# A change to a kernel

A Trainium2 kernel in raw Bass. Each change is traced through the code before it is run; then its result is given, and at the end why.

## The inputs

From the reference program:

~~~python
kernel_name = 'mk_gnn_resnorm_d1_gnn_r8_6c7342'
_drawn_inputs = setup_inputs
def setup_inputs(seed: int=0):
    np.random.seed(seed)
    _w = jnp.asarray
    def _rec_inputs():
        import jax
        import jax.numpy as jnp
        _gk = jax.random.key(seed)
        x = -0.0005121 + 1.001 * jax.random.normal(jax.random.fold_in(_gk, 1), (12500, 64), jnp.float32)
        _s = jax.random.randint(jax.random.fold_in(_gk, 2), (100000,), 0, 12500, jnp.int32)
        _d = jax.random.randint(jax.random.fold_in(_gk, 3), (100000,), 0, 12500, jnp.int32)
        _loop = jnp.arange(12500, dtype=jnp.int32)
        src = jnp.concatenate([_s, _d, _loop])
        dst = jnp.concatenate([_d, _s, _loop])
        _o = jnp.argsort(dst, stable=True)
        src = src[_o]
        dst = dst[_o]
        edge_attr_32 = 0.000216709 + 1.00012 * jax.random.normal(jax.random.fold_in(_gk, 12), (212500, 32), jnp.float32)
        return (x, src, dst, edge_attr_32)
    x, src, dst, edge_attr_32 = _rec_inputs()
    def _L0_gnn_setup():
        import jax, jax.numpy as jnp
        import numpy as np
        N_NODES = 6250
        N_EDGES = 100000
        D_NODE = 64
        D_EDGE = 32
        D_HID = 128
        def _mlp(x, W1, b1, W2, b2):
            return jax.nn.relu(x @ W1 + b1) @ W2 + b2
        key = jax.random.key(seed)
        ks = jax.random.split(key, 12)
        inp = {'nodes': jax.random.normal(ks[0], (N_NODES, D_NODE), dtype=jnp.float32), 'row': jax.random.randint(ks[1], (N_EDGES,), 0, N_NODES, dtype=jnp.int32), 'col': jax.random.randint(ks[2], (N_EDGES,), 0, N_NODES, dtype=jnp.int32), 'edge_features': jax.random.normal(ks[3], (N_EDGES, D_EDGE), dtype=jnp.float32)}
        d_in_msg = 2 * D_NODE + D_EDGE
        inp['mW1'] = jax.random.normal(ks[4], (d_in_msg, D_HID), dtype=jnp.float32) / np.sqrt(d_in_msg)
        inp['mb1'] = jnp.zeros((D_HID,), dtype=jnp.float32)
        inp['mW2'] = jax.random.normal(ks[5], (D_HID, D_NODE), dtype=jnp.float32) / np.sqrt(D_HID)
        inp['mb2'] = jnp.zeros((D_NODE,), dtype=jnp.float32)
        d_in_upd = 2 * D_NODE
        inp['uW1'] = jax.random.normal(ks[6], (d_in_upd, D_HID), dtype=jnp.float32) / np.sqrt(d_in_upd)
        inp['ub1'] = jnp.zeros((D_HID,), dtype=jnp.float32)
        inp['uW2'] = jax.random.normal(ks[7], (D_HID, D_NODE), dtype=jnp.float32) / np.sqrt(D_HID)
        inp['ub2'] = jnp.zeros((D_NODE,), dtype=jnp.float32)
        return inp
    _L0_gnn_all = _L0_gnn_setup()
    _L0_gnn_in = {k: v for k, v in _L0_gnn_all.items() if k in ('mW1', 'mb1', 'mW2', 'mb2', 'uW1', 'ub1', 'uW2', 'ub2')}
    del _L0_gnn_all
    return {'x': x, 'src': src, 'dst': dst, 'edge_attr_32': edge_attr_32, 'L0_gnn_mW1': _L0_gnn_in['mW1'], 'L0_gnn_mb1': _L0_gnn_in['mb1'], 'L0_gnn_mW2': _L0_gnn_in['mW2'], 'L0_gnn_mb2': _L0_gnn_in['mb2'], 'L0_gnn_uW1': _L0_gnn_in['uW1'], 'L0_gnn_ub1': _L0_gnn_in['ub1'], 'L0_gnn_uW2': _L0_gnn_in['uW2'], 'L0_gnn_ub2': _L0_gnn_in['ub2']}
def setup_inputs(seed=0):
    import zlib
    import numpy as np
    out = dict(_drawn_inputs(seed))
    spreads = {'L0_gnn_mb1': (0.0, 0.1),
     'L0_gnn_mb2': (0.0, 0.1),
     'L0_gnn_ub1': (0.0, 0.437),
     'L0_gnn_ub2': (0.0, 0.358)}
    factors = {}
    for name, (base, spread) in spreads.items():
        noise = np.random.default_rng([zlib.crc32(name.encode()), seed]).standard_normal(out[name].shape)
        drawn = base * np.exp(spread * noise) if base else spread * noise
        out[name] = jnp.asarray(drawn.astype(out[name].dtype))
    for name, factor in factors.items():
        out[name] = (out[name] * factor).astype(out[name].dtype)
    return out
~~~

## The kernel

This version passes the check below. Parts that the changes do not touch are left out, as marked.

~~~python
from contextlib import ExitStack
import concourse.bass as bass
from concourse import mybir
F32 = mybir.dt.float32
I32 = mybir.dt.int32
ALU = mybir.AluOpType
ACT = mybir.ActivationFunctionType
AX_X = mybir.AxisListType.X
P = 128
N, E = 12500, 212500
D, DE, H = 64, 32, 128
EPS = 1e-5
TILES = 4
GE = TILES * P
PT = 2 * TILES
PW = PT * P
NG = -(-E // GE)
PAIRS = -(-E // PW)
SLOTS = 4
ITERS = PAIRS // SLOTS
LAST_PAIR = PAIRS - 1
LAST_COUNT = E - LAST_PAIR * PW
TAIL = LAST_COUNT - GE
ET = -(-E // P)
WIN = P - DE
WMAX = N - WIN
NC = 256
NP = NC // 2
CHUNKS = N // NC
LAST = (N - CHUNKS * NC) // 2
LAG = 6
ENDS = CHUNKS + 1 - (ITERS - LAG)
NEAR_END = PAIRS - 3
XC = PT * P
XN = N // XC
XLAST = (N - XN * XC) // 4
XL = 2
TABLE = [(q, P if q < XN else XLAST) for q in range(XN + 1)]
RAW = 5
FIRST = RAW + 1
PREP = 3
DFIRST = 6 * SLOTS
SI, SR = LAST_PAIR // 3, 3
ZEROS_ACT = (1, 3)
ZEROS_DVE = (0, 2, 4, 5, 6)
Q_FITS = 7
Q_WEIGHTS = 8
Q_DST = 4
Q_PAIRS = 9
X_AFTER = {1: 4, 3: 5, 5: 6}
CLEAR = 4096
AHEAD, UPD, Y, CENTER, SQUARES, SCALE, STORE, PUT = -1, 0, 1, 2, 3, 4, 5, 6
STAGES = ((AHEAD, UPD), (Y,), (CENTER, SQUARES), (SCALE, PUT))
GR = H + 1
SUM_ROWS = -(-(N + P) // P) * P
assert SLOTS < RAW < 2 * SLOTS and sorted(ZEROS_ACT + ZEROS_DVE) == list(range(-(-(XN + 1) // XL)))
assert PAIRS == SLOTS * ITERS == SI * SR + 1 and 0 < TAIL < P and LAST <= NP == P and len(STAGES) == SLOTS
assert N == 2 * (CHUNKS * NP + LAST) and N == 4 * (XN * 2 * P + XLAST) and ENDS == 3
def gnn_kernel(nc, x, xT, srcT, dst, dstT, edgeT, mW1, mb1, mW2T, mb2, uW1, ub1, uW2, ub2, out):
    table_src = nc.dram_tensor("table_src", (N, H), F32, kind="Internal").ap()
    table_dst = nc.dram_tensor("table_dst", (N, H), F32, kind="Internal").ap()
    sums_d = nc.dram_tensor("sums_d", (SUM_ROWS, GR), F32, kind="Internal").ap()
    with ExitStack() as ctx:
        def sb(name, shape, dt=F32):
            return ctx.enter_context(nc.sbuf_tensor(name, shape, dt))
        def pb(name, shape):
            return ctx.enter_context(nc.psum_tensor(name, shape, F32))
        def sem(name):
            return ctx.enter_context(nc.semaphore(name))
# ... lines 70 to 75 left out
        idx = sb("idx", [P, SLOTS, PT], I32)
# ... lines 77 to 82 left out
        xwin = sb("xwin", [D + 1, SLOTS, WIN])
# ... lines 84 to 88 left out
        iota = sb("iota", [P, WIN])
        ones = sb("ones", [P, P])
        w_src = sb("w_src", [P, H])
        w_dst = sb("w_dst", [D + 1, H])
        mw2t = sb("mw2t", [D, H])
        mb2c = sb("mb2c", [D, D + 1])
        uw1b = sb("uw1b", [D, H])
        w_agg = sb("w_agg", [H, H])
        w_x = sb("w_x", [D + 1, H])
        ub1c = sb("ub1c", [H, 1])
        uw2 = sb("uw2", [H, D])
        ub2r = sb("ub2r", [1, D])
# ... lines 101 to 134 left out
        g_col_b = lhs[:, 0, GE:GE + P]
        g_spare, g_dcol, g_again, g_to = (deg[:, i:i + 1] for i in range(4))
        mb1b = onehot[:, 0, 0:H]
        g_isrc, g_idst, g_iout = (idx[:, 0, i:i + 1] for i in range(3))
        ps_pre = [pb(f"ps_pre{i}", [P, PW]) for i in range(2)]
        ps_sum = [pb(f"ps_sum{i}", [P, GE]) for i in range(2)]
        ps_win = pb("ps_win", [P, GE])
        ps_node = pb("ps_node", [P, GE])
        ps_turn = [ps_pre[1], ps_node]
        ps_ends = [ps_node[:, :], ps_pre[0][:, 0:GE], ps_pre[0][:, GE:PW]]
        weights_in = sem("weights_in")
        mb1_in = sem("mb1_in")
        node_w_in = sem("node_w_in")
        edge_w_in = sem("edge_w_in")
        w_dst_in = sem("w_dst_in")
# ... lines 150 to 170 left out
        idx_rest_in = sem("idx_rest_in")
        idx_made = sem("idx_made")
# ... lines 173 to 189 left out
        added = sem("added")
# ... lines 191 to 222 left out
        block = ctx.enter_context(nc.Block())
        def after(eng, s, value):
            if not isinstance(value, int) or value > 0:
                eng.wait_ge(s, value)
        def let(eng):
            eng.sem_inc(passed, 1)
        def cols(start, count):
            return slice(start, start + count) if isinstance(start, int) else bass.ds(start, count)
        def pair(it, k, back=0):
            it, k = it + (k - back) // SLOTS, (k - back) % SLOTS
            p = it * SLOTS + k
            return None if isinstance(p, int) and not 0 <= p < PAIRS else (p, it, k)
        def is_last(p):
            return isinstance(p, int) and p == LAST_PAIR
        def hot(k, j, m):
            return onehot[0:m, k, j * WIN:(j + 1) * WIN]
        def parts(p):
            return ((0, TILES, P), (TILES, 1, TAIL)) if is_last(p) else ((0, PT, P),)
        def tiles_of(p):
            return [(first + j, m) for first, t, m in parts(p) for j in range(t)]
        def count_of(p):
            return LAST_COUNT if is_last(p) else PW
        def steps_for_pre(p):
            return 0 if isinstance(p, int) and p < 0 else p + 2 if is_raw(p) else p
        def steps_for_sum(p):
            return 0 if isinstance(p, int) and p < 0 else p + 3
        def steps_for_window(p):
            return p - 2
        def pairs(eng, step, node, tail):
            for it in range(2):
                for k in range(SLOTS):
                    step(it, k)
            with eng.Fori(2, LAG) as it:
                for k in range(SLOTS):
                    step(it, k)
            def both(it, c):
                for k in range(SLOTS):
                    step(it, k)
                    for stage in STAGES[k]:
                        node(c, stage, NP)
            with eng.Fori(LAG, ITERS - 1) as it:
                both(it, it - LAG)
            def end(i, stage):
                c = ITERS - LAG + i
                node(c, stage, NP if c < CHUNKS else LAST, i)
            for i in range(ENDS):
                if i:
                    end(i, AHEAD)
            both(ITERS - 1, ITERS - 1 - LAG)
            end(0, AHEAD)
            end(0, UPD)
            tail(0)
            end(0, Y)
            end(0, CENTER)
            tail(1)
            end(1, UPD)
            end(0, SQUARES)
            tail(2)
            end(1, Y)
            end(0, SCALE)
            end(0, PUT)
            tail(3)
            end(1, CENTER)
            end(1, SQUARES)
            tail(4)
            end(2, UPD)
            end(1, SCALE)
            end(2, Y)
            end(1, PUT)
            end(2, CENTER)
            end(2, SQUARES)
            end(2, SCALE)
            end(2, PUT)
        def is_raw(p):
            return isinstance(p, int) and p < RAW
        def raw(r, j):
            return hid[:, r, j * D:(j + 1) * D] if r < SLOTS else raw_x[:, r - SLOTS, j, :]
        def got(it, k, t):
            first = (RAW + (k - RAW) % SLOTS) // SLOTS
            return (it - first) * (16 * PT) + 16 * t
        def src_by_tile(p, k, j, m):
            ap = idx_all[0:m, p * PT + j:p * PT + j + 1] if isinstance(p, int) else idx[0:m, k, j:j + 1]
            return bass.IndirectOffsetOnAxis(ap=ap, axis=0)
        HALVES = (slice(0, DFIRST * PT), slice(DFIRST * PT, NG * TILES))
        def free(c, slot):
            return c - slot if isinstance(c, int) else c
        def all_nodes(eng, node):
            for k in range(UPD, STORE + 1):
                node(0, k, NP)
            with eng.Fori(1, CHUNKS) as c:
                for k in range(UPD, STORE + 1):
                    node(c, k, NP)
            for k in range(UPD, STORE + 1):
                node(CHUNKS, k, LAST)
        def tiles(eng, tile):
            tile(0, P)
            with eng.Fori(1, ET - 1) as t:
                tile(t, P)
            tile(ET - 1, E - (ET - 1) * P)
        def blocks(eng, part):
            part(0, P)
            with eng.Fori(1, N // P) as b:
                part(b, P)
            part(N // P, N % P)
        def stored(eng, phase):
            for k in range(SLOTS):
                eng.wait_ge(rows_stored[phase][k], 16 * sum(q % SLOTS == k for q, _ in TABLE))
        def load_x(eng, i):
            at = slice(i * XL * XC, min((i + 1) * XL * XC, N))
            eng.dma_start(xdeg[0:D, at], xT[:, at]).then_inc(x_in[i], 16)
        def store_rows(eng, phase, q, m):
            eng.wait_ge(rows_out[phase], q + 1)
            if m == P:
                to = (table_src, table_dst)[phase][q * XC:(q + 1) * XC, :].rearrange("(j p) h -> p j h", j=PT)
                of = rows[phase][:, q % SLOTS, :].rearrange("p (j h) -> p j h", j=PT)
            else:
                to = (table_src, table_dst)[phase][q * XC:q * XC + 4 * m, :].rearrange("(p j) h -> p (j h)", j=4)
                of = rows[phase][0:m, q % SLOTS, 0:4 * H]
            eng.dma_start(to, of).then_inc(rows_stored[phase][q % SLOTS], 16)
        @block.sync
        def _(sp):
            def load_dst(half):
                at = HALVES[half]
                sp.dma_start(dst_i[:, at], dstT[:, at]).then_inc(dst_in[half], 16)
            def load_pair(p, it, k):
                count = count_of(p)
                after(sp, pe_steps, steps_for_pre(p - SLOTS))
                sp.dma_start(lhs[WIN:P, k, 0:count], edgeT[:, cols(p * PW, count)]).then_inc(edge_in[k], 16)
                here = dst[cols(p * PW, count)].rearrange("(a n) -> a n", a=1)
                sp.dma_start(dst_t[0:WIN, k, 0:count], here.broadcast_to([WIN, count])).then_inc(dst_b_in[k], 16)
            def load_window(p, it, k):
                if isinstance(p, int) and SLOTS <= p < SLOTS + PREP:
                    sp.wait_ge(first_wins, 1)
                elif not (isinstance(p, int) and p < SLOTS):
                    sp.wait_ge(pe_steps, steps_for_window(p - SLOTS))
                start = sp.value_load(start_i[0:1, cols(p, 1)], min_val=0, max_val=WMAX)
                sp.dma_start(xwin[0:D, k, :], xT[:, bass.ds(start, WIN)]).then_inc(win_in[k], 16)
            sp.dma_start(idx_all[:, 0:FIRST * PT], srcT[:, 0:FIRST * PT]).then_inc(idx_first_in, 16)
            load_x(sp, 0)
            whole = SI // 16 * 16
            by_three = dst[0:SI * SR * PW].rearrange("(p r n) -> p r n", p=SI, r=SR)
            sp.dma_start(dst_s[0:whole, :, :], by_three[0:whole, :, :]).then_inc(stats_in, 16)
            sp.dma_start(dst_s[whole:SI, :, :], by_three[whole:SI, :, :]).then_inc(stats_in, 16)
            sp.dma_start(dst_x[:, :], dst[E - LAST_COUNT:E].rearrange("(a n) -> a n", a=1)).then_inc(stats_in, 16)
            load_x(sp, 1)
            edge_w = mW1[2 * D:, :].rearrange("p (a h) -> p a h", a=1).broadcast_to([DE, SLOTS, H])
            small = [(rhs[WIN:P, :, :], edge_w, edge_w_in)] + [(to, a, node_w_in) for to, a in (
                (mw2t[:, :], mW2T), (mb2c[:, D:D + 1], mb2), (uw1b[:, :], uW1[D:, :]), (w_x[0:D, :], uW1[0:D, :]),
                (ub1c[:, :], ub1), (uw2[:, :], uW2), (ub2r[:, :], ub2))]
            for q, m in TABLE:
                store_rows(sp, 0, q, m)
                if q == Q_DST:
                    load_dst(0)
                    sp.dma_start(w_dst[0:D, :], mW1[D:2 * D, :]).then_inc(w_dst_in, 16)
                    sp.dma_start(w_dst[D:D + 1, :], mb1).then_inc(w_dst_in, 16)
                if q == Q_PAIRS:
                    sp.wait_ge(starts_ready, 1)
                    for p in range(PREP):
                        load_pair(p, 0, p)
                        load_window(p, 0, p)
                    load_window(PREP, 0, PREP)
                    sp.dma_start(idx_all[:, FIRST * PT:], srcT[:, FIRST * PT:]).then_inc(idx_rest_in, 16)
                if q < len(small):
                    sp.dma_start(small[q][0], small[q][1]).then_inc(small[q][2], 16)
            sp.wait_ge(fits_ready, 1)
            fit = sp.value_load(fits[0:1, 0:1], min_val=0, max_val=1)
            def step(it, k):
                if isinstance(it, int) and (it, k) == (0, 1):
                    load_dst(1)
                if pair(it, k, -SLOTS):
                    load_window(*pair(it, k, -SLOTS))
                if pair(it, k, -PREP):
                    load_pair(*pair(it, k, -PREP))
            def node(c, k, m, i=0):
                if k in (STORE, AHEAD):
                    if i == 0:
                        after(sp, y_made, free(c, i))
                    sp.dma_start(xrow[0:m, i, :, :], x[cols(c * NC, 2 * m), :].rearrange("(p j) f -> p j f", j=2)).then_inc(xrow_in[i], 16)
            with sp.If(fit == 1):
                pairs(sp, step, node, lambda i: None)
                for i in range(ENDS):
                    sp.wait_ge(out_stored[i], 16 if i else 16 * (ITERS - LAG + 1))
            with sp.Else():
                for p in range(PREP):
                    sp.wait_ge(edge_in[p], 16)
                    sp.wait_ge(dst_b_in[p], 16)
                    sp.wait_ge(win_in[p], 16)
                sp.wait_ge(win_in[PREP], 16)
                sp.wait_ge(idx_rest_in, 16)
                sp.wait_ge(onehot_made, 2)
                sp.wait_ge(lhs_made, 2)
                sp.dma_start(mb1b, mb1.broadcast_to([P, H])).then_inc(mb1_in, 16)
                sp.wait_ge(g_zero, 1)
                sp.dma_start(sums_d.rearrange("(r p) g -> p r g", p=P),
                             g_new.rearrange("p (a g) -> p a g", a=1).broadcast_to([P, SUM_ROWS // P, GR])).then_inc(g_cleared, 16)
                def load(t, m):
                    if isinstance(t, int) and t == 0:
# ... lines 420 to 429 left out
                def back(b, m):
                    after(sp, g_turn, b)
                    sp.dma_start(g_old[0:m, :], sums_d[cols(b * P, m), :]).then_inc(g_back, 16)
# ... lines 433 to 436 left out
        def _(pool):
            def then(n, ins):
                ins.then_inc(consts, 1)
                pool.wait_ge(consts, n)
            then(1, nc.gpsimd.memset(ones[:, :], 1.0))
            then(2, nc.gpsimd.memset(ident[:, :], 1.0))
# ... lines 443 to 453 left out
            then(10, nc.gpsimd.memset(bound[:, NEAR_END:PAIRS], float(NC * CHUNKS)))
            pool.wait_ge(idx_first_in, 16)
            for r in range(RAW):
                for j in range(PT):
                    pool.indirect_dma_start(raw(r, j), None, x, src_by_tile(r, r % SLOTS, j, P)).then_inc(raw_got[r], 16)
            pool.wait_ge(fits_ready, 1)
            fit = pool.value_load(fits[0:1, 0:1], min_val=0, max_val=1)
            stored(pool, 0)
            def step(it, k):
                p, it, k = pair(it, k)
                if is_raw(p):
                    return
                if not (isinstance(p, int) and p < 2 * SLOTS):
                    pool.wait_ge(hsum_made, p - SLOTS + 1)
                if not isinstance(p, int):
                    pool.wait_ge(idx_made, p - 2 * SLOTS + 1)
                let(pool)
                for j, m in tiles_of(p):
                    to = gathered_tail if m == TAIL else gathered[k]
                    pool.indirect_dma_start(gath[0:m, k, j * H:(j + 1) * H], None, table_src, src_by_tile(p, k, j, m)).then_inc(to, 16)
            with pool.If(fit == 1):
                pool.wait_ge(idx_rest_in, 16)
                pairs(pool, step, lambda *chunk: None, lambda i: None)
            with pool.Else():
                stored(pool, 1)
                pool.wait_ge(lhs_made, 2)
                for p in range(PREP):
                    pool.wait_ge(edge_in[p], 16)
                    pool.wait_ge(dst_b_in[p], 16)
                nc.gpsimd.memset(g_less, 1.0).then_inc(memsets, 1)
                pool.wait_ge(memsets, 1)
                nc.gpsimd.affine_select(out=g_less, in_=g_less, compare_op=ALU.is_gt, fill=0.0, base=0,
                                        pattern=[[-1, P]], channel_multiplier=1).then_inc(g_consts, 1)
                nc.gpsimd.iota(g_spare, [[0, 1]], base=N, channel_multiplier=1,
                               allow_small_or_imprecise_dtypes=True).then_inc(g_consts, 1)
                pool.wait_ge(g_cleared, 16)
                def tile(t, m):
                    pool.wait_ge(g_isrc_in, t * 16 + 16)
                    pool.wait_ge(g_idst_in, t * 16 + 16)
                    after(pool, g_put, t * 16)
                    let(pool)
                    for got, table, ix, done in ((g_src, table_src, g_isrc, g_src_got), (g_dst, table_dst, g_idst, g_dst_got),
                                                 (g_old, sums_d, g_idst, g_old_got)):
                        pool.indirect_dma_start(got[0:m, :], None, table,
                                                bass.IndirectOffsetOnAxis(ap=ix[0:m, :], axis=0)).then_inc(done, 16)
                    pool.wait_ge(g_done, t + 1)
                    let(pool)
                    pool.indirect_dma_start(sums_d, bass.IndirectOffsetOnAxis(ap=g_iout[0:m, :], axis=0),
                                            g_new[0:m, :], None).then_inc(g_put, 16)
                tiles(pool, tile)
        @block.tensor
        def _(pe):
            pe.wait_ge(weights_in, 16)
            def window(p, it, k):
                pe.wait_ge(win_in[k], it * 16 + 16)
                pe.wait_ge(edge_w_in, 16)
                if not (isinstance(p, int) and p < PREP):
                    pe.wait_ge(rhs_made, p)
                return nc.tensor.matmul(ps_win[0:WIN, k * P:(k + 1) * P], xwin[:, k, :], w_dst[:, :], start=True, stop=True)
            def turn_raw(p):
                pe.wait_ge(raw_got[p], 16 * PT)
                after(pe, hid_made, p - 1)
                for j in range(PT):
                    mm = nc.tensor.transpose(ps_pre[p % 2][0:D, j * P:(j + 1) * P], raw(p, j), ident[:, :])
                mm.then_inc(raw_turned, 1)
            zeroed = {i: (xdeg_zero_act, n + 1) for n, i in enumerate(ZEROS_ACT)}
            zeroed |= {i: (xdeg_zero_dve, n + 2) for n, i in enumerate(ZEROS_DVE)}
            def make_rows(phase, q, m):
                kk, w = ((P, w_src), (D, w_dst))[phase]
                pe.wait_ge(x_in[q // XL], 16)
                pe.wait_ge(*zeroed[q // XL])
                after(pe, rows_out[phase], q - 1)
                for j in range(PT if m == P else 4):
                    of = slice(q * XC + j * P, q * XC + (j + 1) * P) if m == P else slice(q * XC + j, q * XC + 4 * m, 4)
                    mm = nc.tensor.matmul(ps_pre[q % 2][0:m, j * H:(j + 1) * H], xdeg[0:kk, of], w[0:kk, :], start=True, stop=True)
                mm.then_inc(rows_made, 1)
            for q, m in TABLE:
                make_rows(0, q, m)
                if q == Q_FITS:
# ... lines 533 to 538 left out
                    nc.tensor.matmul(ps_sum[0][:, SI * SR:PAIRS], ones[0:1, :], low_x[:, :],
                                     start=True, stop=True).then_inc(bad_summed, 1)
                if q == Q_WEIGHTS:
                    pe.wait_ge(node_w_in, 16 * 7)
                    nc.tensor.matmul(ps_node[:, 0:H], mw2t[:, :], uw1b[:, :], start=True, stop=True)
                    nc.tensor.matmul(ps_node[0:D + 1, H:2 * H], mb2c[:, :], uw1b[:, :], start=True, stop=True).then_inc(node_w, 1)
            pe.wait_ge(fits_ready, 1)
            fit = pe.value_load(fits[0:1, 0:1], min_val=0, max_val=1)
# ... lines 547 to 563 left out
            def summing(p, it, k, part):
                bank = ps_sum[k % 2]
                first, t, m = parts(p)[part]
                pe.wait_ge(hid_made, p + 1 + part)
                pe.wait_ge(onehot_made, p + 1)
                if first == 0:
                    after(pe, added, 2 * (p - 1))
                for j in range(first, first + t):
                    mm = nc.tensor.matmul(bank[:, 0:WIN], hid[0:m, k, j * H:(j + 1) * H], hot(k, j, m),
                                          start=(j == 0), stop=(m == TAIL or j == PT - 1))
                if part == len(parts(p)) - 1:
                    mm = nc.tensor.matmul(bank[:, P:P + WIN], deg[0:WIN, k:k + 1].broadcast_to([WIN, P]), ident[0:WIN, 0:WIN],
                                          start=True, stop=True)
                return mm
            def step(it, k):
                before = pair(it, k, 1)
                if before and is_raw(before[0]):
                    turn_raw(before[0])
                if pair(it, k, 2):
                    done = summing(*pair(it, k, 2), 0)
                if before and is_raw(before[0]):
                    pre(*before)
                if pair(it, k, -1) and not is_raw(pair(it, k, -1)[0]):
                    done = pre(*pair(it, k, -1))
                if pair(it, k, -PREP):
                    done = window(*pair(it, k, -PREP))
                done.then_inc(pe_steps, 1)
            def tail(i):
                if i == 0:
                    summing(*pair(ITERS, 0, 2), 0).then_inc(pe_steps, 1)
                if i == 3:
                    summing(*pair(ITERS, 0, 1), 0)
                    summing(*pair(ITERS, 0, 1), 1).then_inc(pe_steps, 1)
            def node(c, k, m, i=0, general=False):
                bank = ps_ends[i]
                if k == UPD:
                    if general:
                        pe.wait_ge(g_copied, 2 * (N // P + 1))
                    else:
                        done = {CHUNKS - 1: NEAR_END, CHUNKS: PAIRS}[c] if isinstance(c, int) and c >= CHUNKS - 1 else (c + (LAG - 1)) * SLOTS
                        pe.wait_ge(added, 2 * done)
                        if i:
                            pe.wait_ge(hsum_made, PAIRS - 1)
                    after(pe, y_made, free(c, i))
                    if isinstance(c, int) or not general:
                        pe.wait_ge(node_w_out, 2)
                    at = cols(c * NC, 2 * m)
                    nc.tensor.matmul(bank[:, 0:2 * m], w_agg[:, :], agg[:, at], start=True, stop=False)
                    nc.tensor.matmul(bank[:, 0:2 * m], w_x[:, :], xdeg[0:D + 1, at], start=False, stop=True).then_inc(upd_pre, 1)
                if k == Y:
                    pe.wait_ge(upd_made, c + 1)
                    for j in range(2):
                        to = bank[0:m, 2 * P + j * D:2 * P + (j + 1) * D]
                        nc.tensor.matmul(to, upd[:, i, j:2 * m:2], uw2[:, :], start=True, stop=False)
                        mm = nc.tensor.matmul(to, ones[0:1, 0:m], ub2r[:, 0:D], start=False, stop=True)
                    mm.then_inc(y_pre, 1)
            with pe.If(fit == 1):
# ... lines 621 to 623 left out
                mm.then_inc(first_wins, 1)
                pe.wait_ge(rows_out[0], len(TABLE))
                pairs(pe, step, node, tail)
            with pe.Else():
                pe.wait_ge(rows_out[0], len(TABLE))
                pe.wait_ge(w_dst_in, 32)
                for q, m in TABLE:
                    make_rows(1, q, m)
                def tile(t, m):
                    pe.wait_ge(g_e_in, t * 16 + 16)
                    pe.wait_ge(g_col, t + 1)
                    nc.tensor.matmul(ps_pre[0][0:m, 0:H], g_e[:, 0:m], g_w, start=True, stop=True)
                    nc.tensor.transpose(ps_turn[0][0:m, 0:m], g_col_b[0:m, 0:m], ident[0:m, 0:m]).then_inc(g_mm, 1)
                    pe.wait_ge(g_ready, t + 1)
                    nc.tensor.matmul(ps_sum[0][0:m, 0:GR], g_same[0:m, 0:m], g_h[0:m, :], start=True, stop=True).then_inc(g_comb, 1)
                tiles(pe, tile)
                def part(b, m):
                    pe.wait_ge(g_back, b * 16 + 16)
                    after(pe, g_copied, 2 * b)
                    nc.tensor.transpose(ps_turn[0][:, 0:m], g_old[0:m, 0:H], ident[0:m, 0:m])
                    nc.tensor.transpose(ps_turn[1][0:D + 1, 0:m], g_old[0:m, GR - D - 1:GR], ident[0:m, 0:m]).then_inc(g_turn, 1)
                blocks(pe, part)
                all_nodes(pe, lambda c, k, m: node(c, k, m, 0, True))
        @block.scalar
        def _(act):
            act.dma_start(w_src[0:D, :], mW1[0:D, :]).then_inc(weights_in, 16)
            act.wait_ge(consts, 1)
            def zeros(i):
                to = xdeg[D:P, i * XL * XC:min((i + 1) * XL * XC, N)]
                nc.scalar.activation(to, ones[D:P, 0:1].broadcast_to([P - D, to.shape[1]]), ACT.Copy, scale=0.0).then_inc(xdeg_zero_act, 1)
            for i, x in zip(ZEROS_ACT, (2, 3)):
                load_x(act, x)
                zeros(i)
            def copy_raw(p):
                act.wait_ge(raw_turned, p + 1)
                after(act, raw_pre, p)
                nc.scalar.copy(raw_t[0:D, :], ps_pre[p % 2][0:D, :]).then_inc(raw_copied, 1)
            def copy_window(p, it, k):
                act.wait_ge(first_wins, 1) if isinstance(p, int) and p < PREP else act.wait_ge(pe_steps, steps_for_window(p))
                nc.scalar.copy(rhs[0:WIN, k, :], ps_win[0:WIN, k * P:(k + 1) * P]).then_inc(rhs_made, 1)
            def copy_rows(q, m):
                act.wait_ge(rows_made, q + 1)
                after(act, rows_stored[0][q % SLOTS], q // SLOTS * 16)
                width = XC if m == P else 4 * H
                nc.scalar.copy(rows[0][0:m, q % SLOTS, 0:width], ps_pre[q % 2][0:m, 0:width]).then_inc(rows_out[0], 1)
            for q, m in TABLE:
                copy_rows(q, m)
                if q in X_AFTER:
                    load_x(act, X_AFTER[q])
                if q == Q_WEIGHTS:
                    act.wait_ge(node_w, 1)
                    nc.scalar.copy(w_agg[:, :], ps_node[:, 0:H]).then_inc(node_w_out, 1)
                    nc.scalar.copy(w_x[D:D + 1, :], ps_node[D:D + 1, H:2 * H]).then_inc(node_w_out, 1)
            act.wait_ge(fits_ready, 1)
            fit = act.value_load(fits[0:1, 0:1], min_val=0, max_val=1)
            def relu_raw(p):
                after(act, pe_steps, steps_for_sum(p - SLOTS))
                act.wait_ge(raw_pre, p + 1)
                nc.scalar.activation(hid[:, p % SLOTS, :], ps_pre[p % 2][:, :], ACT.Relu).then_inc(hid_made, 1)
                act.wait_ge(hid_made, p + 1)
                act.sem_inc(hsum_made, 1)
            def relu(p, it, k, part):
                first, t, m = parts(p)[part]
                act.wait_ge(hsum_made, p + 1 + part)
                h = hid[0:m, k, first * H:(first + t) * H]
                nc.scalar.activation(h, h, ACT.Relu).then_inc(hid_made, 1)
            def step(it, k):
                before = pair(it, k, 1)
                if before and is_raw(before[0]):
                    copy_raw(before[0])
                    relu_raw(before[0])
                elif before:
                    relu(*before, 0)
                if pair(it, k, 1 - PREP) and not (isinstance(it, int) and pair(it, k, 1 - PREP)[0] < PREP):
                    copy_window(*pair(it, k, 1 - PREP))
            def tail(i):
                if i in (1, 3):
                    relu(*pair(ITERS, 0, 1), i // 2)
            def node(c, k, m, i=0):
                if k == UPD:
                    act.wait_ge(upd_pre, c + 1)
                    after(act, y_pre, free(c, i))
                    nc.scalar.activation(upd[:, i, 0:2 * m], ps_ends[i][:, 0:2 * m], ACT.Relu, bias=ub1c[:, 0:1]).then_inc(upd_made, 1)
                if k == SQUARES:
                    act.wait_ge(yc_made, c + 1)
                    after(act, yout_made, free(c, i))
                    for j in range(2):
                        nc.scalar.activation(sq[0:m, i, j, :], yc[0:m, i, j, :], ACT.Square,
                                             accum_out=stat[0:m, i, 2, j:j + 1]).then_inc(var_made, 1)
                    act.wait_ge(var_made, 2 * c + 2)
                    nc.scalar.activation(stat[0:m, i, 3, :], stat[0:m, i, 2, :], ACT.Sqrt, bias=eps[0:m, 0:1],
                                         scale=1.0 / D).then_inc(dev_made, 1)
                if k in (STORE, PUT):
                    act.wait_ge(yout_made, c + 1)
                    act.dma_start(out[cols(c * NC, 2 * m), :].rearrange("(p j) f -> p j f", j=2),
                                  yout[0:m, i, :, :]).then_inc(out_stored[i], 16)
# ... lines 720 to 726 left out
                def part(b, m):
                    act.wait_ge(g_turn, b + 1)
                    at = cols(b * P, m)
                    nc.scalar.copy(agg[:, at], ps_turn[0][:, 0:m]).then_inc(g_copied, 1)
                    nc.scalar.copy(xdeg[D:D + 1, at], ps_turn[1][D:D + 1, 0:m]).then_inc(g_copied, 1)
# ... lines 732 to 735 left out
        def _(dve):
            steps = [0]
            def link(ins):
                steps[0] += 1
                ins.then_inc(chain, 1)
                dve.wait_ge(chain, steps[0])
            def zeros(i):
                nc.vector.memset(xdeg[D:P, i * XL * XC:min((i + 1) * XL * XC, N)], 0.0).then_inc(xdeg_zero_dve, 1)
# ... lines 744 to 771 left out
            link(nc.vector.tensor_tensor(latest[:, :], latest[:, :], ps_sum[0][0:1, PAIRS:PAIRS + 1], ALU.add))
            nc.vector.tensor_scalar(fits[:, :], latest[:, :], 0.0, None, ALU.is_equal).then_inc(fits_ready, 1)
            nc.vector.tensor_copy(start_i[:, :], ps_sum[0][0:1, 0:PAIRS])
            link(nc.vector.tensor_copy(start_b[:, :], ps_sum[0][:, 0:PAIRS]))
            def relative(half):
                at = HALVES[half]
                groups_of = slice(at.start // PT, at.stop // PT)
                dve.wait_ge(dst_in[half], 16)
                nc.vector.tensor_copy(dst_rel[:, at], dst_i[:, at]).then_inc(dst_made, 1)
                dve.wait_ge(dst_made, 2 * half + 1)
                by_group = dst_rel[:, at].rearrange("p (s t) -> p s t", t=PT)
                count = groups_of.stop - groups_of.start
                starts = start_b[:, groups_of].rearrange("p (s a) -> p s a", a=1)
                nc.vector.tensor_tensor(by_group, by_group, starts.broadcast_to([P, count, PT]), ALU.subtract).then_inc(dst_made, 1)
                dve.wait_ge(dst_made, 2 * half + 2)
            relative(0)
            link(nc.vector.tensor_scalar(place[:, :], start_b[:, :], lane[:, 0:1], None, ALU.add))
            dve.sem_inc(starts_ready, 1)
            def onehots(p, it, k):
                after(dve, pe_steps, steps_for_sum(p - SLOTS))
                for first, t, m in parts(p):
                    to = onehot[0:m, k, first * WIN:(first + t) * WIN].rearrange("p (t w) -> p t w", t=t)
                    at = dst_rel[0:m, cols(p * PT + first, t)].rearrange("p (t a) -> p t a", a=1)
                    nums = iota[0:m, :].rearrange("p (a w) -> p a w", a=1)
                    ins = nc.vector.tensor_tensor(to, nums.broadcast_to([m, t, WIN]), at.broadcast_to([m, t, WIN]), ALU.is_equal)
                ins.then_inc(onehot_made, 1)
            def turned(p, it, k):
                count = count_of(p)
                dve.wait_ge(dst_b_in[k], it * 16 + 16)
                after(dve, pe_steps, steps_for_sum(p - SLOTS))
                whole = lhs[0:WIN, k, 0:count]
                nc.vector.tensor_scalar(whole, whole.bitcast(I32), place[0:WIN, cols(p, 1)], 0.0, ALU.is_equal,
                                        ALU.add, accum_out=deg[0:WIN, k:k + 1]).then_inc(lhs_made, 1)
            for p in range(2):
                turned(p, 0, p)
# ... lines 807 to 810 left out
            def add_gathered(p, it, k, part):
                first, t, m = parts(p)[part]
                if isinstance(p, int) and p == RAW:
                    dve.wait_ge(hsum_made, RAW)
                dve.wait_ge(pe_steps, steps_for_pre(p))
                dve.wait_ge(gathered_tail, 16) if part else dve.wait_ge(gathered[k], got(it, k, t))
                at = slice(first * H, (first + t) * H)
                nc.vector.tensor_tensor(hid[0:m, k, at], ps_pre[k % 2][0:m, at], gath[0:m, k, at], ALU.add).then_inc(hsum_made, 1)
            ends = {}
            def copy_idx(p, it, k):
                if isinstance(p, int) and p == 2 * SLOTS:
                    dve.wait_ge(idx_rest_in, 16)
                nc.vector.tensor_copy(idx[:, k, :], idx_all[:, cols(p * PT, PT)]).then_inc(idx_made, 1)
            def add_sums(p, it, k):
                dve.wait_ge(pe_steps, steps_for_sum(p))
                after(dve, added, 2 * p)
                if isinstance(p, int) and p in ends:
                    start = ends[p]
                else:
                    start = dve.value_load(start_i[0:1, cols(p, 1)], min_val=0, max_val=WMAX)
                at = bass.ds(start, WIN)
                nc.vector.tensor_tensor(agg[:, at], agg[:, at], ps_sum[k % 2][:, 0:WIN], ALU.add).then_inc(added, 1)
                nc.vector.tensor_tensor(xdeg[D:D + 1, at], xdeg[D:D + 1, at], ps_sum[k % 2][D:D + 1, P:P + WIN],
                                        ALU.add).then_inc(added, 1)
            def step(it, k):
                if isinstance(it, int) and (it, k) == (1, 0):
                    relative(1)
                if isinstance(it, int) and (it, k) == (ITERS - 1, 0):
                    ends[LAST_PAIR] = dve.value_load(start_i[0:1, LAST_PAIR:PAIRS], min_val=0, max_val=WMAX)
                before = pair(it, k, 1)
                if before and not is_raw(before[0]):
                    add_gathered(*before, 0)
                ahead = pair(it, k, 1 - SLOTS)
                if ahead and not (isinstance(it, int) and (ahead[0] < 2 * SLOTS or it == ITERS - 1)):
                    copy_idx(*ahead)
                if not (isinstance(it, int) and pair(it, k)[0] < 2):
                    onehots(*pair(it, k))
                after_this = pair(it, k, -1)
                if after_this and not (isinstance(it, int) and after_this[0] < 2):
                    turned(*after_this)
                if pair(it, k, 3):
                    add_sums(*pair(it, k, 3))
            def tail(i):
                if i == 0:
                    add_sums(*pair(ITERS, 0, 3))
                if i == 1:
                    add_gathered(*pair(ITERS, 0, 1), 0)
                if i == 2:
                    add_sums(*pair(ITERS, 0, 2))
                if i == 3:
                    add_gathered(*pair(ITERS, 0, 1), 1)
                if i == 4:
                    add_sums(*pair(ITERS, 0, 1))
            def node(c, k, m, i=0):
                whole = [m, 2, D]
                if k == CENTER:
                    dve.wait_ge(y_pre, c + 1)
                    dve.wait_ge(xrow_in[i], 16 if i else c * 16 + 16)
                    after(dve, yout_made, free(c, i))
                    nc.vector.tensor_tensor(y[0:m, i, :, :], ps_ends[i][0:m, 2 * P:2 * P + 2 * D].rearrange("p (j f) -> p j f", j=2),
                                            xrow[0:m, i, :, :], ALU.add).then_inc(y_made, 1)
                    dve.wait_ge(y_made, c + 1)
                    nc.vector.tensor_reduce(stat[0:m, i, 1, :], y[0:m, i, :, :], AX_X, ALU.add).then_inc(y_sum, 1)
                    dve.wait_ge(y_sum, c + 1)
                    total = stat[0:m, i, 1, :].rearrange("p (j a) -> p j a", a=1)
                    nc.vector.scalar_tensor_tensor(out=yc[0:m, i, :, :], in0=total.broadcast_to(whole), scalar=-1.0 / D,
                                                   in1=y[0:m, i, :, :], op0=ALU.mult, op1=ALU.add).then_inc(yc_made, 1)
                if k == SCALE:
                    dve.wait_ge(dev_made, c + 1)
                    after(dve, out_stored[i], 0 if i else c * 16)
                    nc.vector.reciprocal(stat[0:m, i, 0, :], stat[0:m, i, 3, :]).then_inc(inv_made, 1)
                    dve.wait_ge(inv_made, c + 1)
                    inv = stat[0:m, i, 0, :].rearrange("p (j a) -> p j a", a=1)
                    nc.vector.tensor_tensor(yout[0:m, i, :, :], yc[0:m, i, :, :], inv.broadcast_to(whole), ALU.mult).then_inc(yout_made, 1)
            dve.wait_ge(cleared, 2)
            dve.wait_ge(node_w_in, 16 * 7)
            with dve.If(fit == 1):
                pairs(dve, step, node, tail)
# ... lines 889 to 906 left out
                    def then(ins, n):
                        ins.then_inc(g_step, 1)
                        dve.wait_ge(g_step, t * 10 + n)
# ... lines 910 to 929 left out
def kernel(**inputs):
# ... lines 931 to 935 left out
    def by_tile(a):
        return _np.pad(a, (0, NG * GE - E)).reshape(NG * TILES, P).T
# ... lines 938 to 946 left out
    for name, a in zip(names, laid):
        a = _np.ascontiguousarray(a)
        arrays[f"in_{name}_dram"] = a
        args.append(nc.dram_tensor(f"in_{name}_dram", a.shape, _mybir.dt.from_np(a.dtype), kind="ExternalInput").ap())
    args.append(nc.dram_tensor("out_0_dram", (N, D), F32, kind="ExternalOutput").ap())
# ... lines 952 to 955 left out
~~~

## The check

Each version is built for the chip and then run in the instruction-level simulator with its race detector on. The run must end, and the outputs must be finite and agree with the reference within bounds. A version can fail by a data race, a semaphore race, a deadlock, NaN or inf, wrong values, a read of memory that it has not written, or a refusal by the build. The simulator fills memory that was never written with NaN and refuses most reads of bytes that still belong to an earlier tile.

## Change 1, to the kernel above

~~~diff
--- before.py
+++ after.py
@@ -36,7 +36,7 @@
 XLAST = (N - XN * XC) // 4
 XL = 2
 TABLE = [(q, P if q < XN else XLAST) for q in range(XN + 1)]
-RAW = 5
+RAW = 6
 FIRST = RAW + 1
 PREP = 3
 DFIRST = 6 * SLOTS
@@ -46,8 +46,8 @@
 Q_FITS = 7
 Q_WEIGHTS = 8
 Q_DST = 4
-Q_PAIRS = 9
-X_AFTER = {1: 4, 3: 5, 5: 6}
+Q_PAIRS = 8
+X_AFTER = {0: 3, 1: 4, 3: 5, 5: 6}
 CLEAR = 4096
 AHEAD, UPD, Y, CENTER, SQUARES, SCALE, STORE, PUT = -1, 0, 1, 2, 3, 4, 5, 6
 STAGES = ((AHEAD, UPD), (Y,), (CENTER, SQUARES), (SCALE, PUT))
@@ -138,8 +138,8 @@
         g_isrc, g_idst, g_iout = (idx[:, 0, i:i + 1] for i in range(3))
         ps_pre = [pb(f"ps_pre{i}", [P, PW]) for i in range(2)]
         ps_sum = [pb(f"ps_sum{i}", [P, GE]) for i in range(2)]
-        ps_win = pb("ps_win", [P, GE])
         ps_node = pb("ps_node", [P, GE])
+        ps_iota = pb("ps_iota", [P, GE])
         ps_turn = [ps_pre[1], ps_node]
         ps_ends = [ps_node[:, :], ps_pre[0][:, 0:GE], ps_pre[0][:, GE:PW]]
         weights_in = sem("weights_in")
@@ -236,6 +236,9 @@
             return isinstance(p, int) and p == LAST_PAIR
         def hot(k, j, m):
             return onehot[0:m, k, j * WIN:(j + 1) * WIN]
+        def win(p, k):
+            at = 2 * P + (p // 2 * P if isinstance(p, int) and p < PREP else 0)
+            return ps_sum[(k + 1) % 2][0:WIN, at:at + P]
         def parts(p):
             return ((0, TILES, P), (TILES, 1, TAIL)) if is_last(p) else ((0, PT, P),)
         def tiles_of(p):
@@ -248,11 +251,11 @@
             return 0 if isinstance(p, int) and p < 0 else p + 3
         def steps_for_window(p):
             return p - 2
-        def pairs(eng, step, node, tail):
-            for it in range(2):
+        def pairs(eng, step, node, tail, peeled=2):
+            for it in range(peeled):
                 for k in range(SLOTS):
                     step(it, k)
-            with eng.Fori(2, LAG) as it:
+            with eng.Fori(peeled, LAG) as it:
                 for k in range(SLOTS):
                     step(it, k)
             def both(it, c):
@@ -272,22 +275,23 @@
             end(0, AHEAD)
             end(0, UPD)
             tail(0)
+            tail(1)
             end(0, Y)
+            end(1, UPD)
+            tail(2)
+            tail(3)
             end(0, CENTER)
-            tail(1)
-            end(1, UPD)
             end(0, SQUARES)
-            tail(2)
+            tail(4)
             end(1, Y)
+            tail(5)
+            end(2, UPD)
             end(0, SCALE)
             end(0, PUT)
-            tail(3)
             end(1, CENTER)
             end(1, SQUARES)
-            tail(4)
-            end(2, UPD)
+            end(2, Y)
             end(1, SCALE)
-            end(2, Y)
             end(1, PUT)
             end(2, CENTER)
             end(2, SQUARES)
@@ -359,16 +363,12 @@
                 sp.dma_start(xwin[0:D, k, :], xT[:, bass.ds(start, WIN)]).then_inc(win_in[k], 16)
             sp.dma_start(idx_all[:, 0:FIRST * PT], srcT[:, 0:FIRST * PT]).then_inc(idx_first_in, 16)
             load_x(sp, 0)
+            load_x(sp, 1)
             whole = SI // 16 * 16
             by_three = dst[0:SI * SR * PW].rearrange("(p r n) -> p r n", p=SI, r=SR)
             sp.dma_start(dst_s[0:whole, :, :], by_three[0:whole, :, :]).then_inc(stats_in, 16)
             sp.dma_start(dst_s[whole:SI, :, :], by_three[whole:SI, :, :]).then_inc(stats_in, 16)
             sp.dma_start(dst_x[:, :], dst[E - LAST_COUNT:E].rearrange("(a n) -> a n", a=1)).then_inc(stats_in, 16)
-            load_x(sp, 1)
-            edge_w = mW1[2 * D:, :].rearrange("p (a h) -> p a h", a=1).broadcast_to([DE, SLOTS, H])
-            small = [(rhs[WIN:P, :, :], edge_w, edge_w_in)] + [(to, a, node_w_in) for to, a in (
-                (mw2t[:, :], mW2T), (mb2c[:, D:D + 1], mb2), (uw1b[:, :], uW1[D:, :]), (w_x[0:D, :], uW1[0:D, :]),
-                (ub1c[:, :], ub1), (uw2[:, :], uW2), (ub2r[:, :], ub2))]
             for q, m in TABLE:
                 store_rows(sp, 0, q, m)
                 if q == Q_DST:
@@ -382,8 +382,6 @@
                         load_window(p, 0, p)
                     load_window(PREP, 0, PREP)
                     sp.dma_start(idx_all[:, FIRST * PT:], srcT[:, FIRST * PT:]).then_inc(idx_rest_in, 16)
-                if q < len(small):
-                    sp.dma_start(small[q][0], small[q][1]).then_inc(small[q][2], 16)
             sp.wait_ge(fits_ready, 1)
             fit = sp.value_load(fits[0:1, 0:1], min_val=0, max_val=1)
             def step(it, k):
@@ -463,17 +461,17 @@
                 p, it, k = pair(it, k)
                 if is_raw(p):
                     return
-                if not (isinstance(p, int) and p < 2 * SLOTS):
+                if not (isinstance(p, int) and p < RAW + SLOTS):
                     pool.wait_ge(hsum_made, p - SLOTS + 1)
                 if not isinstance(p, int):
-                    pool.wait_ge(idx_made, p - 2 * SLOTS + 1)
+                    pool.wait_ge(idx_made, p - 3 * SLOTS + 1)
                 let(pool)
                 for j, m in tiles_of(p):
                     to = gathered_tail if m == TAIL else gathered[k]
                     pool.indirect_dma_start(gath[0:m, k, j * H:(j + 1) * H], None, table_src, src_by_tile(p, k, j, m)).then_inc(to, 16)
             with pool.If(fit == 1):
                 pool.wait_ge(idx_rest_in, 16)
-                pairs(pool, step, lambda *chunk: None, lambda i: None)
+                pairs(pool, step, lambda *chunk: None, lambda i: None, peeled=3)
             with pool.Else():
                 stored(pool, 1)
                 pool.wait_ge(lhs_made, 2)
@@ -508,8 +506,8 @@
                 pe.wait_ge(win_in[k], it * 16 + 16)
                 pe.wait_ge(edge_w_in, 16)
                 if not (isinstance(p, int) and p < PREP):
-                    pe.wait_ge(rhs_made, p)
-                return nc.tensor.matmul(ps_win[0:WIN, k * P:(k + 1) * P], xwin[:, k, :], w_dst[:, :], start=True, stop=True)
+                    pe.wait_ge(rhs_made, p - 1)
+                return nc.tensor.matmul(win(p, k), xwin[:, k, :], w_dst[:, :], start=True, stop=True)
             def turn_raw(p):
                 pe.wait_ge(raw_got[p], 16 * PT)
                 after(pe, hid_made, p - 1)
@@ -568,6 +566,7 @@
                 pe.wait_ge(onehot_made, p + 1)
                 if first == 0:
                     after(pe, added, 2 * (p - 1))
+                    pe.wait_ge(rhs_made, min(p + SLOTS, PAIRS) if isinstance(p, int) else p + SLOTS)
                 for j in range(first, first + t):
                     mm = nc.tensor.matmul(bank[:, 0:WIN], hid[0:m, k, j * H:(j + 1) * H], hot(k, j, m),
                                           start=(j == 0), stop=(m == TAIL or j == PT - 1))
@@ -591,8 +590,9 @@
             def tail(i):
                 if i == 0:
                     summing(*pair(ITERS, 0, 2), 0).then_inc(pe_steps, 1)
-                if i == 3:
+                if i == 2:
                     summing(*pair(ITERS, 0, 1), 0)
+                if i == 4:
                     summing(*pair(ITERS, 0, 1), 1).then_inc(pe_steps, 1)
             def node(c, k, m, i=0, general=False):
                 bank = ps_ends[i]
@@ -651,8 +651,14 @@
             def zeros(i):
                 to = xdeg[D:P, i * XL * XC:min((i + 1) * XL * XC, N)]
                 nc.scalar.activation(to, ones[D:P, 0:1].broadcast_to([P - D, to.shape[1]]), ACT.Copy, scale=0.0).then_inc(xdeg_zero_act, 1)
-            for i, x in zip(ZEROS_ACT, (2, 3)):
-                load_x(act, x)
+            edge_w = mW1[2 * D:, :].rearrange("p (a h) -> p a h", a=1).broadcast_to([DE, SLOTS, H])
+            small = [(rhs[WIN:P, :, :], edge_w, edge_w_in)] + [(to, a, node_w_in) for to, a in (
+                (mw2t[:, :], mW2T), (mb2c[:, D:D + 1], mb2), (uw1b[:, :], uW1[D:, :]), (w_x[0:D, :], uW1[0:D, :]),
+                (ub1c[:, :], ub1), (uw2[:, :], uW2), (ub2r[:, :], ub2))]
+            load_x(act, 2)
+            for to, of, done in small:
+                act.dma_start(to, of).then_inc(done, 16)
+            for i in ZEROS_ACT:
                 zeros(i)
             def copy_raw(p):
                 act.wait_ge(raw_turned, p + 1)
@@ -660,7 +666,8 @@
                 nc.scalar.copy(raw_t[0:D, :], ps_pre[p % 2][0:D, :]).then_inc(raw_copied, 1)
             def copy_window(p, it, k):
                 act.wait_ge(first_wins, 1) if isinstance(p, int) and p < PREP else act.wait_ge(pe_steps, steps_for_window(p))
-                nc.scalar.copy(rhs[0:WIN, k, :], ps_win[0:WIN, k * P:(k + 1) * P]).then_inc(rhs_made, 1)
+                after(act, added, 2 * (p - SLOTS))
+                nc.scalar.copy(rhs[0:WIN, k, :], win(p, k)).then_inc(rhs_made, 1)
             def copy_rows(q, m):
                 act.wait_ge(rows_made, q + 1)
                 after(act, rows_stored[0][q % SLOTS], q // SLOTS * 16)
@@ -786,13 +793,14 @@
                 dve.wait_ge(dst_made, 2 * half + 2)
             relative(0)
             link(nc.vector.tensor_scalar(place[:, :], start_b[:, :], lane[:, 0:1], None, ALU.add))
+            link(nc.vector.tensor_copy(ps_iota[:, 0:WIN], iota[:, :]))
             dve.sem_inc(starts_ready, 1)
             def onehots(p, it, k):
                 after(dve, pe_steps, steps_for_sum(p - SLOTS))
                 for first, t, m in parts(p):
                     to = onehot[0:m, k, first * WIN:(first + t) * WIN].rearrange("p (t w) -> p t w", t=t)
                     at = dst_rel[0:m, cols(p * PT + first, t)].rearrange("p (t a) -> p t a", a=1)
-                    nums = iota[0:m, :].rearrange("p (a w) -> p a w", a=1)
+                    nums = ps_iota[0:m, 0:WIN].rearrange("p (a w) -> p a w", a=1)
                     ins = nc.vector.tensor_tensor(to, nums.broadcast_to([m, t, WIN]), at.broadcast_to([m, t, WIN]), ALU.is_equal)
                 ins.then_inc(onehot_made, 1)
             def turned(p, it, k):
@@ -818,7 +826,7 @@
                 nc.vector.tensor_tensor(hid[0:m, k, at], ps_pre[k % 2][0:m, at], gath[0:m, k, at], ALU.add).then_inc(hsum_made, 1)
             ends = {}
             def copy_idx(p, it, k):
-                if isinstance(p, int) and p == 2 * SLOTS:
+                if isinstance(p, int) and p == 3 * SLOTS:
                     dve.wait_ge(idx_rest_in, 16)
                 nc.vector.tensor_copy(idx[:, k, :], idx_all[:, cols(p * PT, PT)]).then_inc(idx_made, 1)
             def add_sums(p, it, k):
@@ -841,7 +849,7 @@
                 if before and not is_raw(before[0]):
                     add_gathered(*before, 0)
                 ahead = pair(it, k, 1 - SLOTS)
-                if ahead and not (isinstance(it, int) and (ahead[0] < 2 * SLOTS or it == ITERS - 1)):
+                if ahead and not (isinstance(it, int) and (ahead[0] < 3 * SLOTS or it == ITERS - 1)):
                     copy_idx(*ahead)
                 if not (isinstance(it, int) and pair(it, k)[0] < 2):
                     onehots(*pair(it, k))
@@ -859,7 +867,7 @@
                     add_sums(*pair(ITERS, 0, 2))
                 if i == 3:
                     add_gathered(*pair(ITERS, 0, 1), 1)
-                if i == 4:
+                if i == 5:
                     add_sums(*pair(ITERS, 0, 1))
             def node(c, k, m, i=0):
                 whole = [m, 2, D]
~~~

### Trace

1. Hunks in order.
- `RAW` 5→6: `raw_x`, `raw_got`, `FIRST`=7, `got`. `Q_PAIRS` 9→8. `X_AFTER` gains 0:3.
- `ps_win` goes and `ps_iota` (one bank) arrives.
- `win(p, k)` puts windows in columns 256 up of `ps_sum[(k+1)%2]`.
- `pairs` gets `peeled=2`, and the end order and tail numbers change.
- sync: `load_x(sp, 1)` earlier; the `small` loads move to scalar.
- gpsimd: hsum guard `p < RAW + SLOTS`, idx wait `p - 3 * SLOTS + 1`, `peeled=3`.
- tensor: `window` waits `rhs_made` p-1; `summing` waits `rhs_made` p+4; tail split 2/4.
- scalar: loads moved; `copy_window` waits `added` 2(p-4).
- vector: `ps_iota` written, one-hots read it; `copy_idx` thresholds become 3*SLOTS; tail 4→5.

2. Constants. PAIRS=208, ITERS=52, LAST_COUNT=532, TAIL=20, XN=12, CHUNKS=48. The assert `SLOTS < RAW < 2 * SLOTS` holds for 6. PSUM: two `ps_pre` of 4 KiB (4 banks), two `ps_sum`, `ps_node`, `ps_iota`: 8 banks.

3. Shared banks. PE step n writes `summing(n-2)` and `window(n+3)`, both to bank n%2. Sums take columns 0..95 and 128..223, windows 256..351, and window 2 uses 384..479. Does the window's `start=True` break an accumulation? The Trainium skill's PSUM page says it clears the bits of the whole bank. The sum group has issued its last matmul before the window, and matmuls complete in program order. The last pair's group, split between tails 2 and 4, sits in bank 1 with no window between; `node` uses `ps_ends`, which is other banks. The partial sum is intact.

4. Bank collisions. DVE `add_sums(n-2)` waits `pe_steps` n+1. ACT `copy_window(n+3)` waits `pe_steps` n+1 and `added` 2(n-1), so it reads after DVE. PE's next use of the bank, `summing(n)` at step n+2, waits `added` 2(n-1) and `rhs_made` n+4. Start: window 3 (bank 0) waits `rhs_made` 2, so window 1 is out; window 4 (bank 1) waits 3, so window 2 is out; `summing(0)` waits 4. Three engines take turns on each bank. The early statistics in `ps_sum[0]` are read before `starts_ready`, which precedes the first `load_window`.

5. Does the new wait loop? PE step n needs `rhs_made` n+2, made at ACT step n-1, which needs PE steps up to n-2 and `add_sums(n-4)` at DVE step n-1, which needs `pe_steps` n-1. In the raw phase ACT step n-1 also needs `raw_pre` n-1 from PE step n-1. Nothing points forward.

6. Raw pair 5. `raw(5, j)` is `raw_x[:, 1, ...]`; its shape is left out. `relu_raw(5)` waits `pe_steps` 4, after `summing(1)` in step 3. `got`: slots 2,3 start at it 1, slots 0,1 at it 2, so pair 6 waits 128 and pair 8 waits 128. `add_gathered` at p==6 waits `hsum_made` 6, so the ACT and DVE increments stay ordered. Pairs 6..9 are the first gathers into slots 2,3,0,1 of `gath`; any alias of `gath` is left out.

7. `ps_iota`. The writer is `tensor_copy(ps_iota[:, 0:WIN], iota)` through `link`, before the one-hots. It is an fp32 write by VectorE, legal in PSUM; the one-hot's other input `dst_rel` is the only non-PSUM tensor input, so one PSUM input per instruction holds.

8. Loads. `node_w_in` still counts seven transfers, `edge_w_in` one. `load_x(3)` after `copy_rows(0)` comes before `make_rows` 6 needs it. At q=8 sync waits `starts_ready`; this needs the fits matmuls after `make_rows` 7 and `dst_in[0]` from q=4, both behind no later store.

9. Index copies on the vector engine. The call is `pairs(dve, step, node, tail)`, unchanged, so DVE peels 2 trips. `ahead = pair(it, k, 1 - SLOTS)` is pair n+3. The guard is `not (isinstance(it, int) and (ahead[0] < 3 * SLOTS or it == ITERS - 1))`.
Peeled trips: n=0..7, ahead=3..10, all below 12, so no copy.
Loop trip it=2, k=0: `it` is a loop value, not an int, so the guard does not skip. ahead=11: `copy_idx(11)` runs and `idx_made` becomes 1. Then n=9 copies 12 (`idx_made` 2), n=10 copies 13 (3). In general `idx_made` = p-10 after copy p.

10. The same count before the change: n=5 copied 8 (count 1), n=6 9, n=7 10, n=8 11; the count after p was p-7, and Pool waited p-2*4+1 = p-7. They agreed.

11. Now Pool. With `peeled=3`, it=3 is the first loop trip, pair 12. It waits `hsum_made` >= 9 and `idx_made` >= 12-12+1 = 1. Value 1 is reached by `copy_idx(11)`, which fills slot 3. Pair 12 reads `idx[0:m, 0, j:j + 1]`, written by `copy_idx(12)`, count 2. Pair 13 waits 2 and needs 3; pair 203 waits 192 and needs 193.

12. Does `hsum_made` supply the missing order? `hsum_made` 9 comes from `add_gathered(8)` in DVE step 9 (n-1=8). In `step`, `add_gathered(*before, 0)` is issued before `copy_idx(*ahead)` with ahead=12. So count 9 fires before the copy of 12 completes. `let(pool)` only increments `passed`. Pool has no other wait for pair 12. The gather's offset read of `idx` slot 0 is therefore unordered with the vector write of the same bytes.

13. `idx_rest_in`: `if isinstance(p, int) and p == 3 * SLOTS` is never true on DVE, since its int copies no longer exist. Is `copy_idx(11)` reading unloaded `idx_all`? Pool waits `idx_rest_in` before gather 6, and DVE waits `gathered[2]` for pair 6 at step 7, before step 8. That order is transitive and holds.

14. Tail. PE: sum 206; end 0 Y; end 1 UPD (`hsum_made` 207 from DVE tail 1, `added` 410 from tail 0); sum 207 part 0 at tail 2; part 1 at tail 4 after ACT tail 3; end 2 UPD waits `added` 416 from DVE tail 5, which needs only tail 4. `summing(206)` waits `rhs_made` min(210,208)=208, reached at ACT step 205. The tail ends.

15. Weighing. The bank sharing, raw pair 5 and tail hold on the printed lines. The index path does not: Pool's threshold assumes the first copied pair is 12, while DVE, peeled by 2, copies 11 first, leaving each wait one short. The missing edge exists at the first loop trip, pair 12, whatever the timing. If Pool is early it also takes stale or unwritten indices. Forecast: a data race on `idx` between `copy_idx` and the indirect gather.

Verdict before the run: it fails with a data race (chance of passing: 5 in 100).

### Result

The version failed with a data race.

~~~text
RaceCondition: Single-core race (core 0)
READ(idx) without proper synchronization with prior op WRITE(idx) which is DVE instruction #71, but this READ is only synchronized with DVE instructions through #70.
Prior Instruction I-3491 : DVE TensorCopy out=[dt.int32@idx_set:[[32, 128], [1, 8]]] in=[dt.int32@idx_all_set:R[DVE_tmp_3500][[1664, 128], [1, 8]]]  update:S[idx_made]++1
Current Instruction I-1007 :  PL DMACopy out=[dt.float32@gath_set:[[4096, 128], [1, 128]]] in=[dt.float32@table_src_set:[[128, 12500], [1, 128]], dt.int32@idx_set:[[32, 128], [1, 1]], R[Pool_last_index_1005]] queue=qPoolDynamic mode=Copy oob_is_err=True cce_op=AluOpType.bypass single_packet=False ant_dge_precooked=False  update:S[gathered0]+=16
~~~

## Trying a fix

Steps 9 to 12 found this. The Pool gather into `gathered0` (pair 12) is ordered with DVE only through #70; the `idx_made` copy is #71. Peeling DVE by three drops the extra `copy_idx(11)`, restores Pool's count, and revives the dead `idx_rest_in` wait of step 13.

~~~diff
--- before.py
+++ after.py
@@ -894,5 +894,5 @@
             dve.wait_ge(node_w_in, 16 * 7)
             with dve.If(fit == 1):
-                pairs(dve, step, node, tail)
+                pairs(dve, step, node, tail, peeled=3)
             with dve.Else():
                 dve.wait_ge(mb1_in, 16)
~~~

With three trips peeled, DVE copies pair 12 first, at step 9, so `idx_made` after pair p is p - 11, exactly Pool's threshold; pair 203 waits 192 and gets it. The copy of 12 waits `idx_rest_in`, which Pool has already required before gather 6. The other vector steps keep their order and counts. The remaining risk is a later fault that the race hid, in the shared `ps_sum` banks or the rearranged tail; both hold when traced. Chance of passing: 86 in 100.

The patched version passed the check.

The pass confirms that `peeled=3` on the vector engine closes the race in the simulator; the patched version was not run on a chip. It cures the fault: the counts agree and no part of the change is given up. The price is four more unrolled vector steps. The `idx_rest_in` wait adds no new order, by step 13. The one-line patch was tested together with the whole change, so the bank sharing and the tail were not tested alone.

## Why change 1 failed

The deciding rule comes from the code: a gather that reads a copied slot must be ordered after its own copy. Here, with Pool's other waits as they stand, only `idx_made` can give that order, so Pool's threshold must reach the count that this copy produces, and `p - 3 * SLOTS + 1` is that count only when pair 12 is the first copy. Before the change, both engines peeled two trips, and the `2 * SLOTS` guard let the int steps make the first copy, pair 8. Pool's wait matched that start.

The Trainium skill's architecture overview says engines run in parallel and meet only through semaphores, so a chip could gather with unwritten or older indices; not run.

The trace in hindsight. Steps 9 to 12 decided it, and they hold.

Step 3 is false in "windows 256..351, and window 2 uses 384..479": `at:at + P` is 128 columns, so 256..383 and 384..511; `0:WIN` bounds the partitions. The ranges still do not meet the sums.

Step 14 is false in "`hsum_made` 207 from DVE tail 1": 207 comes from `add_gathered` of pair 206 in vector step 207, and tail 1 gives 208. It is also false in "`added` 410 from tail 0": `add_sums` of pair 204 in step 207 gives 410, and tail 0 gives 412.

Step 6 left the `raw_x` shape and the `gath` aliases open; the patched version's pass settles them for the checker.

To carry over. When a change moves the first trip at which a producer signals, or peels only one engine's loop, count the semaphore after the first copy inside the loop and compare it with the consumer's wait for that same item, since a guard on `isinstance(it, int)` stops applying at the loop's first trip.
